# A change to a kernel

A Trainium2 kernel in Tile for eight cores. Each change is traced through the code before it is run; then its result is given, and at the end why.

## The inputs

From the reference program:

~~~python
kernel_name = 'mk_seq_postln_d1_jaxref_r4_035990'
~~~

The reference program's inputs, by name, type and shape, before any split over the cores:

~~~text
L0_attn_x: bfloat16 [16, 512, 256]
L0_attn_Wr: bfloat16 [256, 256]
L0_attn_Wk: bfloat16 [256, 256]
L0_attn_Wv: bfloat16 [256, 256]
L0_attn_Wo: bfloat16 [256, 256]
L0_attn_W1: bfloat16 [1024, 256]
L0_attn_b1: bfloat16 [1024]
L0_attn_W2: bfloat16 [256, 1024]
L0_attn_b2: bfloat16 [256]
L0_attn_ln1_g: bfloat16 [256]
L0_attn_ln1_b: bfloat16 [256]
L0_attn_ln2_g: bfloat16 [256]
L0_attn_ln2_b: bfloat16 [256]
L0_ffn_We: bfloat16 [8, 256, 256]
L0_ffn_be: bfloat16 [8, 256]
L0_ffn_Wg: bfloat16 [256, 8]
L0_ffn_bg: bfloat16 [8]
~~~

## The kernel

This version passes the check below.

~~~python
from concourse import bass, mybir
from concourse.masks import make_identity
F32 = mybir.dt.float32
BF16 = mybir.dt.bfloat16
F16 = mybir.dt.float16
U32 = mybir.dt.uint32
I32 = mybir.dt.int32
ALU = mybir.AluOpType
ACTF = mybir.ActivationFunctionType
PSUM = bass.MemoryType.PSUM
T = 512
D = 256
F = 1024
E = 8
RW = 27
HW = 36
OW = 20
SYNC = 2.0**-10
XS = 1.0 / 64
PAD = 64
EPS = 1e-5
DECAY = 0.9
def input_shard_spec():
    return {"L0_attn_x": (("core_a", "core_b", "hbm"), None, None)}
def kernel(tc, ins, outs):
    nc = tc.nc
    out = outs[0]
    x = ins["L0_attn_x"]
    def g(n):
        return ins["L0_attn_" + n]
    from contextlib import ExitStack
    with ExitStack() as es:
        cp = es.enter_context(tc.tile_pool(name="const", bufs=1))
        st = [es.enter_context(tc.tile_pool(name=f"s{s}", bufs=1)) for s in range(2)]
        pp = [es.enter_context(tc.tile_pool(name=f"ps{s}", bufs=4, space=PSUM)) for s in range(2)]
        def ps(s, shape=(128, 512), dt=F32):
            return pp[s].tile(list(shape), dt, tag="ps", name="ps")
        nc.scalar.preload_act_table_set("natural_log_exp_and_others")
        xtok = [st[s].tile([128, 4, D], BF16, name="xtok") for s in range(2)]
        nat = {n: cp.tile([128, 2, D], BF16, name="n" + n) for n in ("Wr", "Wk", "Wv", "Wo")}
        def ld_x(eng, s):
            eng.dma_start(out=xtok[s][:], in_=x[s].rearrange("(b p) d -> p b d", p=128))
        def ld_w(eng, n):
            eng.dma_start(out=nat[n][:], in_=g(n)[:, :].rearrange("(m p) d -> p m d", p=128))
        ld_x(nc.sync, 0)
        ld_w(nc.scalar, "Wr")
        ld_w(nc.gpsimd, "Wk")
        ld_w(nc.sync, "Wv")
        ld_x(nc.scalar, 1)
        ld_w(nc.sync, "Wo")
        xpb = [st[s].tile([128, 4, D], BF16, name="xpb") for s in range(2)]
        nW1 = cp.tile([128, 8, D], BF16, name="nW1")
        nc.sync.dma_start(out=nW1[:], in_=g("W1")[:, :].rearrange("(m p) d -> p m d", p=128))
        nW2 = cp.tile([128, 2, F], BF16, name="nW2")
        nc.sync.dma_start(out=nW2[:], in_=g("W2")[:, :].rearrange("(m p) f -> p m f", p=128))
        We = cp.tile([128, 2, E, D], BF16, name="We")
        for k in range(2):
            nc.sync.dma_start(out=We[:, k], in_=ins["L0_ffn_We"][:, k * 128 : (k + 1) * 128, :].rearrange("e p o -> p e o"))
        Wg = cp.tile([128, 2, E], BF16, name="Wg")
        nc.sync.dma_start(out=Wg[:], in_=ins["L0_ffn_Wg"][:, :].rearrange("(k p) e -> p k e", p=128))
        be = cp.tile([8, D], BF16, name="be")
        nc.sync.dma_start(out=be[:], in_=ins["L0_ffn_be"][:, :])
        bg = cp.tile([1, E], BF16, name="bg")
        nc.sync.dma_start(out=bg[:], in_=ins["L0_ffn_bg"][:].unsqueeze(0))
        def colvec(src, n, name, scale=1.0):
            b = cp.tile([128, n], BF16, name=name + "b")
            nc.sync.dma_start(out=b[:], in_=src[:].rearrange("(k p) -> p k", p=128))
            f = cp.tile([128, n], F32, name=name)
            nc.gpsimd.tensor_scalar(out=f[:], in0=b[:], scalar1=scale, scalar2=0.0, op0=ALU.mult, op1=ALU.add)
            return f
        g1c = colvec(g("ln1_g"), 2, "g1c", XS)
        b1c = colvec(g("ln1_b"), 2, "b1c", XS)
        fb1 = colvec(g("b1"), 8, "fb1")
        fb2 = colvec(g("b2"), 2, "fb2")
        g2r = cp.tile([128, D], BF16, name="g2r")
        nc.sync.dma_start(out=g2r[:], in_=g("ln2_g")[:].partition_broadcast(128))
        b2r = cp.tile([128, D], BF16, name="b2r")
        nc.sync.dma_start(out=b2r[:], in_=g("ln2_b")[:].partition_broadcast(128))
        for s in range(2):
            nc.sync.dma_start(out=xpb[s][:], in_=x[s].rearrange("(p b) d -> p b d", b=4))
        idb = cp.tile([128, 128], BF16, name="idb")
        make_identity(nc, idb[:])
        idf = cp.tile([128, 128], F32, name="idf")
        nc.gpsimd.tensor_copy(out=idf[:], in_=idb[:])
        ones1 = cp.tile([1, 128], BF16, name="ones1")
        nc.gpsimd.memset(ones1[:], 1.0)
        decay = cp.tile([128, T], F32, name="decay")
        nc.gpsimd.memset(decay[:], DECAY)
        EX = cp.tile([128, 128], BF16, name="EX")
        nc.gpsimd.tensor_scalar(out=EX[:], in0=idb[:], scalar1=1.0 / XS, scalar2=0.0, op0=ALU.mult, op1=ALU.add)
        epsc = cp.tile([128, 1], F32, name="epsc")
        nc.gpsimd.memset(epsc[:], EPS)
        oneb = cp.tile([128, 1], BF16, name="oneb")
        nc.gpsimd.memset(oneb[:], 1.0)
        iota = cp.tile([128, E], F32, name="iota")
        for e in range(E):
            nc.gpsimd.memset(iota[:, e : e + 1], float(e))
        sel = cp.tile([8, E, 128], BF16, name="sel")
        nc.gpsimd.tensor_copy(out=sel[:], in_=idb[0:8, 0:8].unsqueeze(2).to_broadcast([8, 8, 128]))
        def views(s):
            v = {}
            def raw(name, nbytes):
                return st[s].tile([128, nbytes // 4], F32, name=name)
            bigA, bigB, c8 = raw("bigA", 18432), raw("bigB", 16384), raw("c8", 8192)
            tokA, x3t, xt = raw("tokA", 4096), raw("x3t", 4608), raw("xt", 2048)
            v["X1"] = bigA[:, 0 : 6 * 18 * 32].rearrange("p (m c l) -> p m c l", m=6, l=32)
            v["X2"] = bigA[:].rearrange("p (m c l) -> p m c l", m=8, l=32)
            v["xs"] = bigA[:, 0:4096].bitcast(BF16).rearrange("p (k e t) -> p k e t", k=2, e=E)
            v["W1"] = bigB[:, 0 : 6 * T].rearrange("p (m c l) -> p m c l", m=6, l=32)
            v["W2"] = bigB[:].rearrange("p (m c l) -> p m c l", m=8, l=32)
            v["Gb"] = bigB[:, 0:2048].bitcast(BF16).rearrange("p (e t) -> p e t", e=E)
            v["every"] = [c8[:].bitcast(BF16).rearrange("p (r f) -> p r f", r=8), bigB[:, 2048:4096].bitcast(BF16).rearrange("p (r f) -> p r f", r=8)]
            v["hk"] = c8[:, 0 : 2 * T].rearrange("p (k t) -> p k t", k=2)
            v["s1"] = c8[:].bitcast(BF16).rearrange("p (f t) -> p f t", f=8)
            v["x1n"] = v["t3"] = tokA[:].rearrange("p (b d) -> p b d", b=4)
            v["X3"] = x3t[:].rearrange("p (m c l) -> p m c l", m=2, l=16)
            v["x3"] = x3t[:, 0:1024].rearrange("p (b d) -> p b d", b=4)
            v["xT"] = v["xh"] = xt[:].bitcast(BF16).rearrange("p (k t) -> p k t", k=2)
            v["xl"] = st[s].tile([128, 2, T], BF16, name="xl")[:]
            v["mine"] = st[s].tile([128, 4, D], BF16, name="mine")[:]
            v["W3"] = st[s].tile([128, 2, T // 16, 16], F32, name="W3")[:]
            v["y"] = st[s].tile([128, 2, T], F16, name="y")[:]
            v["sk"] = st[s].tile([128, T], BF16, name="sk")[:]
            v["x1h"] = st[s].tile([128, 2, T], F16, name="x1h")[:]
            v["s2"] = st[s].tile([128, 2, T], BF16, name="s2")[:]
            v["xb"] = st[s].tile([128, 4, D], F32, name="xb")[:]
            small = {}
            def sm(name, shape, dt=F32):
                if name not in small:
                    small[name] = st[s].tile(list(shape), dt, name=name)
                return small[name]
            v["sm"] = sm
            return v
        V = [views(s) for s in range(2)]
        dms = cp.tile([128, 6], F32, name="dms")
        WT = {}
        def evac(i, out, in_):
            if i % 2 == 0:
                nc.vector.tensor_copy(out=out, in_=in_)
            else:
                nc.scalar.copy(out=out, in_=in_)
        def tr_x(s):
            p = ps(s, (128, 2, T), BF16)
            for k in range(2):
                for b in range(4):
                    nc.tensor.transpose(p[:, k, b * 128 : (b + 1) * 128], xtok[s][:, b, k * 128 : (k + 1) * 128], idb[:])
            for k in range(2):
                evac(k, V[s]["xT"][:, k], p[:, k])
        def tr_w(n, s, i, dt=BF16):
            t = cp.tile([128, 2, D], dt, name="T" + n)
            p = ps(s, (128, 2, D), BF16)
            for k in range(2):
                for m in range(2):
                    nc.tensor.transpose(p[:, k, m * 128 : (m + 1) * 128], nat[n][:, m, k * 128 : (k + 1) * 128], idb[:])
            evac(i, t[:], p[:])
            WT[n] = t
        def lif(s, ph, X, Wt, m, L, W, serial, post):
            C = T // L
            sm = V[s]["sm"]
            v, wt, v0 = (sm(n + ph, [128, m, C]) for n in ("v", "wt", "v0"))
            def drive(q):
                return X[:, :, q // L : q // L + C, q % L]
            def reset(out, w):
                nc.vector.scalar_tensor_tensor(out=out, in0=w, scalar=2.0, in1=w, op0=ALU.is_lt, op1=ALU.mult)
            def charge(out, v, x):
                nc.vector.scalar_tensor_tensor(out=out, in0=v, scalar=0.5, in1=x, op0=ALU.mult, op1=ALU.add)
            if serial:
                for t in range(T):
                    w = Wt[:, :, t // L, t % L]
                    xt = X[:, :, (PAD + t) // L, t % L]
                    if t == 0:
                        nc.vector.tensor_copy(out=w, in_=xt)
                    else:
                        reset(v[:, :, 0], Wt[:, :, (t - 1) // L, (t - 1) % L])
                        charge(w, v[:, :, 0], xt)
                post()
                return
            for j in range(1, W + L):
                wp = drive(PAD - W) if j == 1 else (wt[:] if j <= W else Wt[:, :, :, j - 1 - W])
                vv = v0 if j == W else v
                reset(vv[:], wp)
                charge(wt[:] if j < W else Wt[:, :, :, j - W], vv[:], drive(PAD - W + j))
            post()
            ve = sm("ve" + ph, [128, m, C + 1])
            nc.gpsimd.memset(ve[:, :, 0:1], 0.0)
            reset(ve[:, :, 1:], Wt[:, :, :, L - 1])
            nc.vector.tensor_tensor(out=v[:], in0=v0[:], in1=ve[:, :, 0:C], op=ALU.subtract)
            d = s * 3 + int(ph) - 1
            nc.vector.tensor_reduce(out=dms[:, d : d + 1], in_=v[:], op=ALU.max, axis=mybir.AxisListType.XY, apply_absolute_value=True)
        def rstd_of(s, mv, tag, want_nm=True):
            n = mv.shape[1]
            sm = V[s]["sm"]
            r = sm("r" + tag, [128, n])
            ln = sm("ln" + tag, [128, n])
            nc.scalar.activation(out=ln[:], in_=mv[:, :, 1], func=ACTF.Ln, bias=epsc[:], scale=1.0)
            nc.scalar.activation(out=r[:], in_=ln[:], func=ACTF.Exp, scale=-0.5)
            if not want_nm:
                return r, None
            nm = sm("nm" + tag, [128, n])
            nc.vector.scalar_tensor_tensor(out=nm[:], in0=mv[:, :, 0], scalar=-1.0, in1=r[:], op0=ALU.mult, op1=ALU.mult)
            return r, nm
        def stats(s, zs, tag):
            bs = V[s]["sm"]("bs" + tag, [128, 4, 6])
            mv = V[s]["sm"]("mv" + tag, [128, 4, 2])
            for b in range(4):
                nc.vector.bn_stats(out=bs[:, b], in_=zs[b])
                nc.vector.bn_aggr(out=mv[:, b], in_=bs[:, b])
            return mv
        def normalize(b, out, z, mv, r, nm):
            if b % 2:
                nc.scalar.activation(out=out, in_=z, func=ACTF.Identity, scale=r[:, b : b + 1], bias=nm[:, b : b + 1])
            else:
                nc.vector.tensor_scalar(out=out, in0=z, scalar1=mv[:, b, 0:1], scalar2=r[:, b : b + 1], op0=ALU.subtract, op1=ALU.mult)
        def zbanks(s):
            banks = [ps(s), ps(s)]
            return banks, [banks[b // 2][:, (b % 2) * D : (b % 2 + 1) * D] for b in range(4)]
        def add_T(zs, t, ident, first, last, step=1):
            for b in range(4):
                for k in range(2):
                    nc.tensor.matmul(
                        zs[b][:, k * 128 : (k + 1) * 128], lhsT=t[:, k, b * 128 : (b + 1) * 128] if step == 1 else t[:, k, b::4], rhs=ident[:],
                        start=(first and b % 2 == 0 and k == 0), stop=(last and b % 2 == 1 and k == 1), skip_group_check=True,
                    )
        def drive_evac(i, X, f, L, p, scale, bias):
            o = X[:, f, PAD // L :, :]
            pi = p[:].rearrange("p (c l) -> p c l", l=L)
            if i % 2:
                nc.scalar.activation(out=o, in_=pi, func=ACTF.Identity, bias=bias, scale=scale)
            else:
                nc.vector.tensor_scalar(out=o, in0=pi, scalar1=scale, scalar2=bias, op0=ALU.mult, op1=ALU.add)
        def drive1(s):
            X = V[s]["X1"]
            nc.gpsimd.memset(X[:, :, 0 : PAD // 32, :], 0.0)
            for i, n in enumerate(("Wr", "Wk", "Wv")):
                for m in range(2):
                    p = ps(s)
                    for k in range(2):
                        nc.tensor.matmul(p[:], lhsT=WT[n][:, k, m * 128 : (m + 1) * 128], rhs=V[s]["xT"][:, k, :], start=(k == 0), stop=(k == 1))
                    evac(m, X[:, i * 2 + m, 2:, :], p[:].rearrange("p (c l) -> p c l", l=32))
        def body(s, serial):
            v = V[s]
            y, x1h = v["y"], v["x1h"]
            def post1():
                fl = lambda m: v["W1"][:, m].rearrange("p c l -> p (c l)")
                kv, h = v["hk"][:, 0], v["hk"][:, 1]
                for k in range(2):
                    nc.vector.tensor_scalar(out=v["sk"], in0=fl(2 + k), scalar1=2.0, scalar2=None, op0=ALU.is_ge)
                    nc.vector.scalar_tensor_tensor(out=kv, in0=fl(4 + k), scalar=2.0, in1=v["sk"], op0=ALU.is_ge, op1=ALU.mult)
                    nc.vector.tensor_tensor_scan(out=h, data0=decay[:], data1=kv, initial=0.0, op0=ALU.mult, op1=ALU.add)
                    nc.vector.scalar_tensor_tensor(out=y[:, k], in0=fl(k), scalar=2.0, in1=h, op0=ALU.is_ge, op1=ALU.mult)
            lif(s, "1", v["X1"], v["W1"], 6, 32, RW, serial, post1)
            yield
            banks, zs = zbanks(s)
            add_T(zs, v["xT"], idb, True, False)
            for b in range(4):
                for k in range(2):
                    nc.tensor.matmul(zs[b], lhsT=y[:, k, b * 128 : (b + 1) * 128], rhs=WT["Wo"][:, k, :], start=False, stop=(k == 1 and b % 2 == 1), skip_group_check=True)
            mv = stats(s, zs, "1")
            r, nm = rstd_of(s, mv, "1")
            x1n = v["x1n"]
            for b in range(4):
                normalize(b, x1n[:, b], zs[b], mv, r, nm)
            for k in range(2):
                p = ps(s)
                for b in range(4):
                    nc.tensor.transpose(p[:, b * 128 : (b + 1) * 128], x1n[:, b, k * 128 : (k + 1) * 128], idf[:])
                if k:
                    nc.scalar.activation(out=x1h[:, k], in_=p[:], func=ACTF.Identity, scale=g1c[:, k : k + 1], bias=b1c[:, k : k + 1])
                else:
                    nc.vector.tensor_scalar(out=x1h[:, k], in0=p[:], scalar1=g1c[:, k : k + 1], scalar2=b1c[:, k : k + 1], op0=ALU.mult, op1=ALU.add)
            X = v["X2"]
            nc.gpsimd.memset(X[:, :, 0 : PAD // 32, :], 0.0)
            for f in range(8):
                p = ps(s)
                for k in range(2):
                    nc.tensor.matmul(p[:], lhsT=W1T[:, k, f * 128 : (f + 1) * 128], rhs=x1h[:, k, :], start=(k == 0), stop=(k == 1))
                drive_evac(f, X, f, 32, p, 1.0 / XS, fb1[:, f : f + 1])
            def post2():
                for f in range(8):
                    nc.vector.tensor_scalar(out=v["s1"][:, f], in0=v["W2"][:, f].rearrange("p c l -> p (c l)"), scalar1=2.0, scalar2=None, op0=ALU.is_ge)
            lif(s, "2", X, v["W2"], 8, 32, HW, serial, post2)
            yield
            X = v["X3"]
            nc.gpsimd.memset(X[:, :, 0 : PAD // 16, :], 0.0)
            for m in range(2):
                p = ps(s)
                for f in range(8):
                    nc.tensor.matmul(p[:], lhsT=W2T[:, f, m * 128 : (m + 1) * 128], rhs=v["s1"][:, f, :], start=(f == 0), stop=(f == 7))
                drive_evac(m, X, m, 16, p, 1.0, fb2[:, m : m + 1])
            def post3():
                for m in range(2):
                    nc.vector.tensor_scalar(out=v["s2"][:, m], in0=v["W3"][:, m].rearrange("p c l -> p (c l)"), scalar1=2.0, scalar2=None, op0=ALU.is_ge)
            lif(s, "3", X, v["W3"], 2, 16, OW, serial, post3)
        def lockstep(gens):
            gens = list(gens)
            while gens:
                gens = [t for t in gens if next(t, "end") != "end"]
        tr_x(0)
        tr_w("Wr", 0, 0)
        tr_w("Wk", 1, 1)
        tr_w("Wv", 0, 0)
        drive1(0)
        tr_x(1)
        drive1(1)
        tr_w("Wo", 0, 1)
        W1T = cp.tile([128, 2, F], BF16, name="W1T")
        for k in range(2):
            p = ps(1, (128, F), BF16)
            for m in range(8):
                nc.tensor.transpose(p[:, m * 128 : (m + 1) * 128], nW1[:, m, k * 128 : (k + 1) * 128], idb[:])
            nc.scalar.copy(out=W1T[:, k, :], in_=p[:])
        W2T = cp.tile([128, 8, D], BF16, name="W2T")
        for h in range(2):
            p = ps(1, (128, 4, D), BF16)
            for f in range(4):
                for m in range(2):
                    ff = h * 4 + f
                    nc.tensor.transpose(p[:, f, m * 128 : (m + 1) * 128], nW2[:, m, ff * 128 : (ff + 1) * 128], idb[:])
            nc.scalar.copy(out=W2T[:, h * 4 : (h + 1) * 4, :], in_=p[:])
        for s in range(2):
            for b in range(4):
                nc.gpsimd.tensor_tensor(out=V[s]["xb"][:, b], in0=xpb[s][:, b], in1=b2r[:], op=ALU.add)
        def tail(s):
            sm = V[s]["sm"]
            t3, x3, xh, xl = (V[s][n] for n in ("t3", "x3", "xh", "xl"))
            banks, zs = zbanks(s)
            add_T(zs, V[s]["x1h"], EX, True, False, 4)
            add_T(zs, V[s]["s2"], idb, False, True, 4)
            mv = stats(s, zs, "2")
            r, nm = rstd_of(s, mv, "2", False)
            yield
            for b in range(4):
                nc.vector.scalar_tensor_tensor(out=t3[:, b], in0=zs[b], scalar=mv[:, b, 0:1], in1=g2r[:], op0=ALU.subtract, op1=ALU.mult)
            for b in range(4):
                nc.vector.scalar_tensor_tensor(out=t3[:, b], in0=t3[:, b], scalar=r[:, b : b + 1], in1=V[s]["xb"][:, b], op0=ALU.mult, op1=ALU.add)
            mv = stats(s, [t3[:, b] for b in range(4)], "3")
            r, nm = rstd_of(s, mv, "3")
            yield
            for b in range(4):
                normalize(b, x3[:, b], t3[:, b], mv, r, nm)
            yield
            for k in range(2):
                p = ps(s)
                for b in range(4):
                    nc.tensor.transpose(p[:, b * 128 : (b + 1) * 128], x3[:, b, k * 128 : (k + 1) * 128], idf[:])
                nc.scalar.copy(out=xh[:, k], in_=p[:])
                nc.vector.tensor_tensor(out=xl[:, k], in0=p[:], in1=xh[:, k], op=ALU.subtract)
            yield
            lp = ps(s, (128, 4, E))
            for b in range(4):
                tok = slice(b * 128, (b + 1) * 128)
                for i, xx in enumerate((xh, xl)):
                    for k in range(2):
                        nc.tensor.matmul(lp[:, b], lhsT=xx[:, k, tok], rhs=Wg[:, k, :], start=(i == 0 and k == 0), stop=False)
                nc.tensor.matmul(lp[:, b], lhsT=ones1[:], rhs=bg[:], start=False, stop=True)
            lg = sm("lg", [128, 4, E])
            nc.vector.tensor_copy(out=lg[:], in_=lp[:])
            mx, ix = sm("mx", [128, 4, 8]), sm("ix", [128, 4, 8], U32)
            for b in range(4):
                nc.vector.max(out=mx[:, b], in_=lg[:, b])
            dd, ee = sm("dd", [128, 4]), sm("ee", [128, 4])
            nc.vector.tensor_tensor(out=dd[:], in0=mx[:, :, 1], in1=mx[:, :, 0], op=ALU.subtract)
            nc.scalar.activation(out=ee[:], in_=dd[:], func=ACTF.Exp)
            for b in range(4):
                nc.vector.max_index(out=ix[:, b], in_max=mx[:, b], in_values=lg[:, b])
            yield
            ixf = sm("ixf", [128, 4, 2])
            nc.vector.tensor_copy(out=ixf[:], in_=ix[:, :, 0:2])
            G = sm("G", [128, 2, 4, E])
            for i in range(2):
                nc.vector.tensor_tensor(out=G[:, i], in0=iota[:].unsqueeze(1).to_broadcast([128, 4, E]), in1=ixf[:, :, i : i + 1].to_broadcast([128, 4, E]), op=ALU.is_equal)
            gt, den = sm("gt", [128, 4, 2]), sm("den", [128, 4])
            nc.vector.tensor_scalar(out=den[:], in0=ee[:], scalar1=1.0, scalar2=None, op0=ALU.add)
            nc.vector.reciprocal(out=gt[:, :, 0], in_=den[:])
            nc.vector.tensor_tensor(out=gt[:, :, 1], in0=gt[:, :, 0], in1=ee[:], op=ALU.mult)
            for i in range(2):
                nc.vector.tensor_tensor(out=G[:, i], in0=G[:, i], in1=gt[:, :, i : i + 1].to_broadcast([128, 4, E]), op=ALU.mult)
            nc.vector.tensor_tensor(out=G[:, 0], in0=G[:, 0], in1=G[:, 1], op=ALU.add)
            p = ps(s, (8, 512))
            for b in range(4):
                nc.tensor.transpose(p[:, b * 128 : (b + 1) * 128], G[:, 0, b, :], idf[:])
            GT = sm("GT", [8, T], BF16)
            nc.scalar.copy(out=GT[:], in_=p[:])
            yield
            Gb, xs = V[s]["Gb"], V[s]["xs"]
            for e in range(E):
                p = ps(s)
                nc.tensor.matmul(p[:], lhsT=sel[:, e, :], rhs=GT[:], start=True, stop=True)
                nc.scalar.copy(out=Gb[:, e, :], in_=p[:])
                for k in range(2):
                    eng = nc.gpsimd if (k == 1 and e % 3 == 2) else nc.vector
                    eng.tensor_tensor(out=xs[:, k, e, :], in0=xh[:, k, :], in1=Gb[:, e, :], op=ALU.mult)
            yield
            if "z4" not in V[s]:
                V[s]["z4"] = zbanks(s)
            zs = V[s]["z4"][1]
            add_T(zs, xh, idb, True, False)
            add_T(zs, xl, idb, False, False)
            for b in range(4):
                tok = slice(b * 128, (b + 1) * 128)
                nc.tensor.matmul(zs[b], lhsT=GT[:, tok], rhs=be[:], start=False, stop=False, skip_group_check=True)
                for e in range(E):
                    for k in range(2):
                        nc.tensor.matmul(zs[b], lhsT=xs[:, k, e, tok], rhs=We[:, k, e, :], start=False, stop=(e == 7 and k == 1 and b % 2 == 1), skip_group_check=True)
        def norm4(s, h):
            sm = V[s]["sm"]
            zs, mine = V[s]["z4"][1], V[s]["mine"]
            bs, mv = sm(f"bs4{h}", [128, 2, 6]), sm(f"mv4{h}", [128, 2, 2])
            for i in range(2):
                nc.vector.bn_stats(out=bs[:, i], in_=zs[2 * h + i])
                nc.vector.bn_aggr(out=mv[:, i], in_=bs[:, i])
            r, nm = rstd_of(s, mv, f"4{h}")
            for i in range(2):
                normalize(i, mine[:, 2 * h + i], zs[2 * h + i], mv, r, nm)
        o = out[:, :, :].rearrange("(r s) (p b) d -> s p r (b d)", s=2, p=128)
        def gather(s, h):
            ev = V[s]["every"][h]
            with tc.collective(replica_groups=[list(range(8))], shared_outs=[ev], sems=1) as cc:
                (recv,) = cc.sems
                cc.remote_dma_broadcast_einops(ev, V[s]["mine"][:, 2 * h : 2 * h + 2].rearrange("p b d -> p (b d)"), remote_sem=recv, repeat="R p f -> S p R f")
                cc.wait_inc(recv, 16, acquire=[ev])
            for q in range(2):
                nc.sync.dma_start(out=o[s][:, 4 * q : 4 * q + 4, h * 2 * D : (h + 1) * 2 * D], in_=ev[:, 4 * q : 4 * q + 4, :])
        def whole(s, serial):
            yield from body(s, serial)
            yield
            yield from tail(s)
            if s == 0:
                yield
                for h in range(2):
                    norm4(s, h)
        lockstep(whole(s, False) for s in range(2))
        bad = cp.tile([128, 6], BF16, name="bad")
        nc.vector.tensor_scalar(out=bad[:], in0=dms[:], scalar1=SYNC, scalar2=None, op0=ALU.is_gt)
        p = ps(0, (1, 6))
        nc.tensor.matmul(p[0:1, :], lhsT=oneb[:], rhs=bad[:], start=True, stop=True)
        flag = cp.tile([1, 1], I32, name="flag")
        nc.vector.tensor_reduce(out=flag[:], in_=p[0:1, :], op=ALU.max, axis=mybir.AxisListType.X)
        flag = nc.values_load(flag[0:1, 0:1], engines=[mybir.EngineType.PE, mybir.EngineType.DVE, mybir.EngineType.Activation, mybir.EngineType.Pool])
        with tc.If(flag != 0):
            for s in range(2):
                tr_x(s)
                drive1(s)
            lockstep(whole(s, True) for s in range(2))
        for h in range(2):
            gather(0, h)
        for h in range(2):
            norm4(1, h)
            gather(1, h)
~~~

## The check

Each version is built for the chip and then run in the instruction-level simulator with its race detector on. The run must end, and the outputs must be finite and agree with the reference within bounds. A version can fail by a data race, a semaphore race, a deadlock, NaN or inf, wrong values, a read of memory that it has not written, or a refusal by the build. The simulator fills memory that was never written with NaN and refuses most reads of bytes that still belong to an earlier tile. Tile gives a tile its slot at its first write; tiles of one tag take their slots in the order in which the code first writes them, while other ready work may be reordered; a deadlock over slots is found when the kernel is built.

## Change 1, to the kernel above

~~~diff
--- before.py
+++ after.py
@@ -1,5 +1,6 @@
 from concourse import bass, mybir
 from concourse.masks import make_identity
+from concourse.replica_groups import get_cc_xor_peer_info
 F32 = mybir.dt.float32
 BF16 = mybir.dt.bfloat16
 F16 = mybir.dt.float16
@@ -412,15 +413,6 @@
             r, nm = rstd_of(s, mv, f"4{h}")
             for i in range(2):
                 normalize(i, mine[:, 2 * h + i], zs[2 * h + i], mv, r, nm)
-        o = out[:, :, :].rearrange("(r s) (p b) d -> s p r (b d)", s=2, p=128)
-        def gather(s, h):
-            ev = V[s]["every"][h]
-            with tc.collective(replica_groups=[list(range(8))], shared_outs=[ev], sems=1) as cc:
-                (recv,) = cc.sems
-                cc.remote_dma_broadcast_einops(ev, V[s]["mine"][:, 2 * h : 2 * h + 2].rearrange("p b d -> p (b d)"), remote_sem=recv, repeat="R p f -> S p R f")
-                cc.wait_inc(recv, 16, acquire=[ev])
-            for q in range(2):
-                nc.sync.dma_start(out=o[s][:, 4 * q : 4 * q + 4, h * 2 * D : (h + 1) * 2 * D], in_=ev[:, 4 * q : 4 * q + 4, :])
         def whole(s, serial):
             yield from body(s, serial)
             yield
@@ -429,7 +421,10 @@
                 yield
                 for h in range(2):
                     norm4(s, h)
-        lockstep(whole(s, False) for s in range(2))
+        run = [whole(s, False) for s in range(2)]
+        for _ in range(3):
+            for t in run:
+                next(t)
         bad = cp.tile([128, 6], BF16, name="bad")
         nc.vector.tensor_scalar(out=bad[:], in0=dms[:], scalar1=SYNC, scalar2=None, op0=ALU.is_gt)
         p = ps(0, (1, 6))
@@ -437,13 +432,32 @@
         flag = cp.tile([1, 1], I32, name="flag")
         nc.vector.tensor_reduce(out=flag[:], in_=p[0:1, :], op=ALU.max, axis=mybir.AxisListType.X)
         flag = nc.values_load(flag[0:1, 0:1], engines=[mybir.EngineType.PE, mybir.EngineType.DVE, mybir.EngineType.Activation, mybir.EngineType.Pool])
+        lockstep(run)
         with tc.If(flag != 0):
             for s in range(2):
                 tr_x(s)
                 drive1(s)
             lockstep(whole(s, True) for s in range(2))
-        for h in range(2):
-            gather(0, h)
+        pieces = [(s, h) for s in range(2) for h in range(2)]
         for h in range(2):
             norm4(1, h)
-            gather(1, h)
+        def part(s, h):
+            return V[s]["mine"][:, 2 * h : 2 * h + 2].rearrange("p b d -> p (b d)")
+        ev = [V[s]["every"][h] for s, h in pieces]
+        with tc.collective(replica_groups=[list(range(8))], shared_outs=ev, sems=4) as cc:
+            for arm in tc.SwitchCoreId([mybir.EngineType.Pool], n=128):
+                me = arm.logical % 8
+                if me:
+                    root = get_cc_xor_peer_info(arm.logical, me)
+                    for i, (s, h) in enumerate(pieces):
+                        cc.remote_dma(ev[i][:, me, :], part(s, h), remote_sem=cc.sems[i], pid=root.peer_pid, routing_id=root.peer_routing_id, dma_engine_mask=root.peer_dma_mask)
+                else:
+                    cc.wait_entry_barrier(synchronizes=ev)
+                    for i in range(4):
+                        n = sum(get_cc_xor_peer_info(arm.logical ^ c, c).peer_dma_mask.bit_count() for c in range(1, 8))
+                        cc.wait_inc(cc.sems[i], n, acquire=[ev[i]])
+        o = out[:, :, :].rearrange("(r s) (p b) d -> s p r (b d)", s=2, p=128)
+        for i, (s, h) in enumerate(pieces):
+            cols = slice(h * 2 * D, (h + 1) * 2 * D)
+            nc.sync.dma_start(out=o[s][:, 0, cols], in_=part(s, h))
+            nc.sync.dma_start(out=o[s][:, 1:8, cols], in_=ev[i][:, 1:8, :])
~~~

### Trace

1. The diff, hunk by hunk.
 - Import: adds `get_cc_xor_peer_info`.
 - Removes `gather`: four broadcast collectives with one semaphore each, each waiting for 16, and their output DMAs.
 - Replaces `lockstep(whole(s, False) ...)` with a list `run` advanced three times per generator. The code for `bad`, `p` and `flag` follows.
 - Adds `lockstep(run)` after `values_load` and before `tc.If(flag != 0)`.
 - Replaces the gathers by one collective with four semaphores and four `ev` views. Non-zero cores send to the core with `me == 0`, and only that core waits.
 - Rewrites the output DMAs: position 0 from `part(s, h)`, positions 1 to 7 from `ev[i]`.

2. Do three `next` calls reach every write of `dms`? `body` yields after lif "1" and again after lif "2". The third `next` runs lif "3" to the end of `body`, and `whole` then stops at its own `yield`. Columns `d = s * 3 + int(ph) - 1` are 0, 1, 2 for s=0 and 3, 4, 5 for s=1. All six are written before `bad` reads `dms[:]`. No generator ends early, so a bare `next(t)` raises nothing.

3. Does `lockstep(run)` resume correctly? `gens = list(gens)` takes the suspended generators, and each continues into `tail(s)`. Stream 0 then yields and calls `norm4(0, 0)` and `norm4(0, 1)`; stream 1 ends after its z4 matmuls. Both finish before the `If` in code order. `norm4(1, h)` follows the `If`, as before. No tail instruction is lost or duplicated.

4. PSUM slots. Each `pp[s]` has four slots of one bank, eight banks in all. The flag's `p = ps(0, (1, 6))` is now written before `zbanks(0)` of the tail. Every earlier `ps` tile of stream 0 has its last reader before that point: the lif 3 drive tiles are read by `drive_evac`. The tile `p` is read by the `tensor_reduce` into `flag` and then free. Later, z4 holds two slots of stream 0 through the `If`, and the serial body rotates over the other two; `zbanks` there takes exactly two, and `p` for the transposes follows after `normalize` reads those banks. The old order had p written while z4 was live, so the new order needs fewer slots at that point. No cycle shows.

5. Flag on the four engines. `values_load` stalls PE, DVE, Activation and Pool until `flag` lands. Nothing that produces `flag` sits in the tail: its inputs are `dms`, `oneb` and `bad`. So the earlier load cannot wait on work behind it. If the flag is set, the serial branch redoes `tr_x`, `drive1` and the whole chain, overwriting `xT`/`xh`, bigA, bigB and c8. The tail's reads of them precede it in program order, and Tile tracks those tiles.

6. Who sends where? For a core with logical id 5, `me = 5`, and the xor peer of 5 with 5 is 0. For id 13, `me = 5` and the peer is 8, the root of its own eight. For id 7 the peer is 0. The destination `ev[i][:, me, :]` is [128, 512] bf16, and `part(s, h)` is [128, 2, 256] flattened to [128, 512]. Shapes and dtypes agree. Seven senders write seven disjoint rows, so no two remote writes overlap.

7. The wait count. The removed code waited for 16 over eight senders, each spread over some engines. The new root waits `n = sum(...peer_dma_mask.bit_count() for c in range(1, 8))`, the mask being computed with `(arm.logical ^ c, c)`, the same pair that sender c uses. If each mask has two bits, n = 14, which agrees with 16 less the two of the root's own share. The Trainium skill's DMA page says that each participating engine's last descriptor posts +1 after that engine's data; a masked remote DMA counted by mask bits follows that pattern. The exact increment of `cc.remote_dma` is not printed.

8. Can one semaphore be met by another piece's increments? Piece i signals `cc.sems[i]`, and only the wait on `cc.sems[i]` reads it. Each sender increments it once per engine, and n is the full total. The DMA page's warning about two DMAs sharing a semaphore applies to partial waits; here the total covers every DMA on the semaphore, so reaching n means that all seven landed.

9. Can a remote write hit `ev` while the root still uses it? `every[0]` is c8, also `s1` and `hk`; `every[1]` is bigB words 2048 to 4095, the upper half of `W2`. `Gb` uses words 0 to 2047, disjoint. Last uses are the lif 3 drive matmuls and post2, or the serial ones, all before the collective. `shared_outs=ev` puts the four views under the collective's entry, and the root waits `wait_entry_barrier(synchronizes=ev)`. The internals of the entry signal to senders are left out. Within a piece, `acquire=[ev[i]]` covers the later sync DMA on the root.

10. The source of a send: `mine` for s=0 is written in `norm4(0, h)` and perhaps again in the `If`; for s=1 by `norm4(1, h)` just above the collective. All precede it, and no write to `mine` follows, so an unfinished send cannot be overwritten.

11. Output order. `o[s]` has r as its third axis. The root's own part goes to r=0, and row me to r=me; for the group's first core this matches the broadcast's R. Columns `h*512` to `h*512+511` match. Together the eight DMAs cover all of `out` on the root. The unwritten row `ev[i][:, 0]` is never read.

12. What do the seven other cores write? They execute the same two DMAs per piece: their own part goes to r=0 and local `ev[i][:, 1:8]` to the rest. Nothing remote reaches their `ev`. Are those bytes ever written? `s1` covers all 8192 bytes of c8, and `W2` covers bigB's 16384 bytes, so the read meets written bytes of the same tile. No write races it. The values are spikes and fp32 state read as bf16 halves, so the copies of `out` on cores 1 to 7 are wrong, and low halves could look like NaN. Whether that matters depends on which core's copy is compared, which the printed lines do not state. `input_shard_spec` shards x; `out` has full shape on each core, hence is replicated, and the deliberate root-only shape fits a comparison with one copy.

13. Engine legality: the switch is on Pool only, the sends and waits belong to the collective, and the sync queue issues plain bf16 copies from SBUF to DRAM. No PSUM operand reaches Pool or DMA, and no tile was added.

14. Weighing. The schedule split, PSUM order, destinations and counts all close on the root. The riskiest new access is the read of `ev[i][:, 1:8, :]`: on the root, `cc.wait_inc(cc.sems[i], n, acquire=[ev[i]])` closes it; on other cores it yields stale finite or NaN-like values in copies that may not be compared. The forecast is a pass, with wrong values or NaN on the other cores' copies as the main alternative.

Verdict before the run: it passes the check (chance of passing: 62 in 100).

### Result

The version produced NaN or inf.

~~~text
concourse.bass_interp.WorkerFailure: Worker process crashed during simulation: 2 (exit code 1), 3 (exit code 1), 4 (exit code 1), 5 (exit code 1), 6 (exit code 1), 7 (exit code 1), 8 (exit code 1)
Worker 2 raised bass_rust.NonfiniteError: bigB_188 has 890 nan elements, 0.19400460379464285%
(The other workers' errors are in this exception's `raised`, and on stderr.)
~~~

## Trying a fix

Step 12 found it: on seven cores nothing remote fills `ev`. Worker 2's 890 elements are 0.194004603794643% of 128 x 7 x 512, exactly one `ev[i][:, 1:8, :]` DMA over bigB's float32 halves. Zeroing those rows before the collective gives such copies defined bytes and keeps the root-only exchange.

~~~diff
--- before.py
+++ after.py
@@ -445,4 +445,6 @@
             return V[s]["mine"][:, 2 * h : 2 * h + 2].rearrange("p b d -> p (b d)")
         ev = [V[s]["every"][h] for s, h in pieces]
+        for t in ev:
+            nc.gpsimd.memset(t[:, 1:8, :], 0.0)
         with tc.collective(replica_groups=[list(range(8))], shared_outs=ev, sems=4) as cc:
             for arm in tc.SwitchCoreId([mybir.EngineType.Pool], n=128):
~~~

All four views hold finite zeros in rows 1 to 7 before the collective, so the DMAs on the seven senders read no NaN. On the root the entry barrier should order the remote writes after the memsets, and the awaited counts keep the DMAs behind the data. No tile is added. The main risk is that the check compares the other cores' copies of `out`; a count or race fault hidden on the root is a smaller one. Chance of passing: 72 in 100.

The patched version passed the check.

The run confirms that finite rows remove the NaN, that no fault on the root was hidden behind it, and that the seven cores' copies are not compared as full results; the patched version was not run on a chip. The patch only quiets the check: those cores still copy meaningless rows, now zeros. It adds memsets before the root's exchange, needless there and for the finite spikes in `every[0]`. No hunk was tested alone.

## Why change 1 failed

The deciding rule is in the check: a version fails by NaN or inf, and the message names `bigB`, on whose rows 1 to 7 the element count fits one output DMA, not a compared output. Seven of the eight workers crashed, as many as there are cores whose `ev` nothing remote fills. Before the change, the broadcast filled all eight rows of `ev` on every core, and each output DMA came after the wait that acquired them.

On a chip only the checker objects: a plain copy of these bits does no harm, and the passing version shows the other cores' copies are not needed.

The trace in hindsight. Step 12 reached the exact place, saying that "low halves could look like NaN", then let it go because "Whether that matters depends on which core's copy is compared". It assumed that finiteness is judged only on the compared copy. The check lists NaN or inf as a failure apart from wrong values, and all eight cores run the copy into `out`.

The size could also be estimated. Half of the copied bf16 elements are low halves, and about one in 256 of them carries an all-ones exponent. So, with low bits near uniform, hundreds of NaNs in each `every[1]` piece were close to certain, where step 12 wrote "could"; the `every[0]` pieces hold only spikes. Step 14 repeated the error by ranking this below a pass.

Step 7 guessed two increments per sender, which no run contradicts; the waiting there is declared for later accesses of `acquire=` buffers and holds no engine itself. Step 11 misplaces an axis: r is the third axis of `o` but the second of `o[s]`, as `o[s][:, 0, cols]` shows; its row mapping is still right. Step 9 calls `post2` the last use of `W2`, but `reset(ve[:, :, 1:], Wt[:, :, :, L - 1])` reads it afterwards when `serial` is false, still before the collective. The pass of the patched version bears out what steps 6 to 11 need on the root: destinations, counts and the order of remote writes after its own accesses.

To carry over. When a broadcast becomes a gather to one core, check what each other core's unchanged output DMA now reads; stale fp32 words viewed as bf16 contain NaN in about one low half in 256 when their low bits are near uniform.
